# A change to a kernel

A Trainium2 kernel in raw Bass. Each change is traced through the code before it is run; then its result is given, and at the end why.

## The inputs

From the reference program:

~~~python
kernel_name = 'mk_gnn_preln_d1_gnn_r8_573406'
_drawn_inputs = setup_inputs
def setup_inputs(seed: int=0):
    np.random.seed(seed)
    _w = jnp.asarray
    def _rec_inputs():
        import jax
        import jax.numpy as jnp
        _gk = jax.random.key(seed)
        x = -0.000202 + 1 * jax.random.normal(jax.random.fold_in(_gk, 1), (6250, 128), jnp.float32)
        src = jax.random.randint(jax.random.fold_in(_gk, 2), (200000,), 0, 6250, jnp.int32)
        dst = jnp.minimum((6250 * jax.random.uniform(jax.random.fold_in(_gk, 3), (200000,)) ** 2.0).astype(jnp.int32), 49999)
        _o = jnp.argsort(dst, stable=True)
        src = src[_o]
        dst = dst[_o]
        edge_attr_128 = -5.16925e-05 + 1.00005 * jax.random.normal(jax.random.fold_in(_gk, 12), (200000, 128), jnp.float32)
        return (x, src, dst, edge_attr_128)
    x, src, dst, edge_attr_128 = _rec_inputs()
    def _L0_gnn_setup():
        import jax, jax.numpy as jnp
        import numpy as np
        C = 128
        N_NODES = 6250
        N_EDGES = 100000
        BN_EPS = 1e-05
        def batchnorm(h, w, b):
            mu = jnp.mean(h, axis=0)
            var = jnp.mean((h - mu) ** 2, axis=0)
            return (h - mu) * jax.lax.rsqrt(var + BN_EPS) * w + b
        key = jax.random.key(seed)
        ks = jax.random.split(key, 10)
        lim1 = 1.0 / np.sqrt(2 * C)
        lim2 = 1.0 / np.sqrt(2 * C)
        return {'x': jax.random.normal(ks[0], (N_NODES, C), dtype=jnp.float32), 'edge_index': jax.random.randint(ks[1], (2, N_EDGES), 0, N_NODES), 'edge_attr': jax.random.normal(ks[2], (N_EDGES, C), dtype=jnp.float32), 'u': jax.random.normal(ks[3], (256, C), dtype=jnp.float32), 'batch': jax.random.randint(ks[4], (N_NODES,), 0, 256), 'w1': jax.random.uniform(ks[5], (C, 2 * C), jnp.float32, -lim1, lim1), 'b1': jax.random.uniform(ks[6], (C,), jnp.float32, -lim1, lim1), 'bn1_w': jnp.ones((C,), jnp.float32), 'bn1_b': jnp.zeros((C,), jnp.float32), 'w2': jax.random.uniform(ks[7], (C, 2 * C), jnp.float32, -lim2, lim2), 'b2': jax.random.uniform(ks[8], (C,), jnp.float32, -lim2, lim2), 'bn2_w': jnp.ones((C,), jnp.float32), 'bn2_b': jnp.zeros((C,), jnp.float32)}
    _L0_gnn_all = _L0_gnn_setup()
    _L0_gnn_in = {k: v for k, v in _L0_gnn_all.items() if k in ('u', 'w1', 'b1', 'bn1_w', 'bn1_b', 'w2', 'b2', 'bn2_w', 'bn2_b')}
    del _L0_gnn_all
    return {'x': x, 'src': src, 'dst': dst, 'edge_attr_128': edge_attr_128, 'L0_gnn_u': _L0_gnn_in['u'], 'L0_gnn_w1': _L0_gnn_in['w1'], 'L0_gnn_b1': _L0_gnn_in['b1'], 'L0_gnn_bn1_w': _L0_gnn_in['bn1_w'], 'L0_gnn_bn1_b': _L0_gnn_in['bn1_b'], 'L0_gnn_w2': _L0_gnn_in['w2'], 'L0_gnn_b2': _L0_gnn_in['b2'], 'L0_gnn_bn2_w': _L0_gnn_in['bn2_w'], 'L0_gnn_bn2_b': _L0_gnn_in['bn2_b']}
def setup_inputs(seed=0):
    import zlib
    import numpy as np
    out = dict(_drawn_inputs(seed))
    spreads = {'L0_gnn_bn1_w': (1.0, 0.586),
     'L0_gnn_bn1_b': (0.0, 0.8),
     'L0_gnn_bn2_w': (1.0, 0.2),
     'L0_gnn_bn2_b': (0.0, 0.1)}
    factors = {'L0_gnn_b1': 8.0, 'L0_gnn_b2': 8.0}
    for name, (base, spread) in spreads.items():
        noise = np.random.default_rng([zlib.crc32(name.encode()), seed]).standard_normal(out[name].shape)
        drawn = base * np.exp(spread * noise) if base else spread * noise
        out[name] = jnp.asarray(drawn.astype(out[name].dtype))
    for name, factor in factors.items():
        out[name] = (out[name] * factor).astype(out[name].dtype)
    return out
~~~

## The kernel

This version passes the check below. Parts that the changes do not touch are left out, as marked.

~~~python
from contextlib import ExitStack
import concourse.bass as bass
from concourse import mybir
F32 = mybir.dt.float32
BF16 = mybir.dt.bfloat16
I32 = mybir.dt.int32
U32 = mybir.dt.uint32
ALU = mybir.AluOpType
ACT = mybir.ActivationFunctionType
AX_X = mybir.AxisListType.X
ds = bass.ds
P = 128
K = 4
GE = P * K
U = 12
H = 3
CU = U // H
EB = 6
NPS = 3
PU = U // 2
WIN = 48
WARM = 96
BANK = 512
LN_EPS = 1e-5
BN_EPS = 1e-5
LT = 7
def wait(eng, sem, value):
    if isinstance(value, int) and value <= 0:
        return
    eng.wait_ge(sem, value)
def norm(it, s, unroll):
    return it + s // unroll, s % unroll
def exists(it):
    return not (isinstance(it, int) and it < 0)
def gnn_kernel(nc, x, src, dst, edge_attr, w1, b1, bn1_w, bn1_b, w2, b2, bn2_w, bn2_b, out):
    N, C = x.shape
    E = edge_attr.shape[0]
    assert C == P
    NT = -(-N // P)
    NP = NT * P
    N_LAST = N - (NT - 1) * P
    LTURNS = NT // LT
    assert LTURNS * LT == NT
    FULL = E // GE
    TURNS = FULL // U
    SHORT = FULL - TURNS * U
    assert TURNS >= 3 and SHORT == EB and FULL % H == 0
    TAIL_ROWS = (E - FULL * GE) // K
    assert 0 < TAIL_ROWS < P and FULL * GE + TAIL_ROWS * K == E
    GROUPS = FULL + 1
    BLK = -(-GROUPS // P)
    B_ROWS = FULL - (BLK - 1) * P
    TAIL_E = TAIL_ROWS * K
    TAIL = (TURNS, SHORT)
    CHUNKS = FULL // H
    SWIN = BANK
    NWIN = -(-N // SWIN)
    TABLE = max(NWIN * SWIN, N + WIN)
    CH = BANK
    CHF = N // CH
    U3 = 2
    TURNS3 = CHF // U3
    assert TURNS3 * U3 == CHF and TURNS3 >= 3
    CH_TAIL = N - CHF * CH
    assert CH_TAIL <= P
    p_dram = nc.dram_tensor("p_table", [NP, C], F32, kind="Internal").ap()
    z_dram = nc.dram_tensor("z_edges", [CHUNKS + 1, P, H * GE], F32, kind="Internal").ap()
    base_dram = nc.dram_tensor("base_row_dram", [BLK * P], I32, kind="Internal").ap()
    with ExitStack() as ctx:
        def sb(name, shape, dt=F32):
            return ctx.enter_context(nc.sbuf_tensor(name, shape, dt))
        def sem(name):
            return ctx.enter_context(nc.semaphore(name))
        ps = ctx.enter_context(nc.psum_tensor("ps", [P, 8, BANK], F32))
        ident = sb("ident", [P, P])
        ones_bf = sb("ones_bf", [P, P], BF16)
        minus_half = sb("minus_half", [P, LT])
        minus_one = sb("minus_one", [P, LT])
        ln_eps = sb("ln_eps", [P, LT])
        iota = sb("iota", [P, SWIN])
        w1_sb = sb("w1_sb", [P, 2 * C])
        w2_sb = sb("w2_sb", [P, 2 * C])
        wT = sb("wT", [P, 4, C])
        b1_rows = sb("b1_rows", [P, C])
        vecs = sb("vecs", [P, 5])
        x_sb = sb("x_sb", [P, NT, C])
        hT = sb("hT", [P, NP])
        agg = sb("agg", [P, 2, TABLE])
        agg_flat = agg[:, :, :].rearrange("p a n -> p (a n)")
        src_idx = sb("src_idx", [P, GROUPS, K], I32)
        rel_dst = sb("rel_dst", [P, GROUPS, K])
        abs_dst = sb("abs_dst", [P, GROUPS, K])
        base_row = sb("base_row", [1, BLK * P], I32)
        flag = sb("flag", [1, 1], I32)
        IB = BLK * GE
        assert 5 * IB <= 2 * TABLE
        raw = [agg_flat[:, i * IB:(i + 1) * IB] for i in range(5)]
        src_raw = raw[0].bitcast(I32).rearrange("p (j e) -> p j e", j=BLK)
        dst_raw = raw[1].bitcast(I32).rearrange("p (j e) -> p j e", j=BLK)
        src_f, dst_f, rel_f = [r.rearrange("p (j e) -> p j e", j=BLK) for r in raw[2:5]]
        dmin = sb("dmin", [P, BLK])
        dmax = sb("dmax", [P, BLK])
        dspan = sb("dspan", [P, BLK])
        dspan1 = sb("dspan1", [P, 1])
        span_all = sb("span_all", [1, 1])
        base_i = sb("base_i", [P, BLK], I32)
        ln_st = sb("ln_st", [P, LT, 6])
        ln_mv = sb("ln_mv", [P, LT, 2])
        rstd = sb("rstd", [P, LT])
        ln_bias = sb("ln_bias", [P, LT])
        edge_buf = sb("edge_buf", [P, 2 * EB + U + 4, GE])
        e_buf = edge_buf[:, 0:EB, :]
        z_buf = edge_buf[:, EB:2 * EB, :]
        g_buf = edge_buf[:, 2 * EB:2 * EB + U, :]
        t_buf = edge_buf[:, 2 * EB + U:, :]
        zi_buf = edge_buf[:, 0:U, :]
        f_buf = g_buf[:, 0:6, :]
        m_buf = g_buf[:, 6:12, :]
        x_buf = t_buf
        idx_now = sb("idx_now", [P, U, K], I32)
        hot_bf = sb("hot_bf", [P, NPS, K, WIN], BF16)
        one_hot = sb("one_hot", [P, NPS, 2, K, WARM])
        win_sum = sb("win_sum", [P, 2, 2, WIN])
        stats = sb("stats", [P, GROUPS, 6])
        bn_mv = sb("bn_mv", [P, 2])
        bn_k = sb("bn_k", [P, 5])
        stats2 = sb("stats2", [P, CHF + 1, 6])
        bn2_mv = sb("bn2_mv", [P, 2])
        bn2_k = sb("bn2_k", [P, 5])
        h_st = e_buf[:, 0:2, :].rearrange("p a b -> p (a b)")[:, 0:LT * P]
        hT_st = e_buf[:, 2:4, :].rearrange("p a b -> p (a b)")[:, 0:LT * P]
        p_st = e_buf[:, 4:6, :].rearrange("p a b -> p (a b)")[:, 0:LT * P]
        x_cleared = sem("x_cleared")
        x_first = sem("x_first")
        x_in = sem("x_in")
        w_in = sem("w_in")
        vec_in = sem("vec_in")
        idx_cleared = sem("idx_cleared")
        src_in = sem("src_in")
        dst_in = sem("dst_in")
        ident_zero = sem("ident_zero")
        consts_ready = sem("consts_ready")
        w_turned = sem("w_turned")
        wT_ready = sem("wT_ready")
        idx_float = sem("idx_float")
        dminmax = sem("dminmax")
        rel_ready = sem("rel_ready")
        base_ready = sem("base_ready")
# ... lines 149 to 153 left out
        idx_turned = sem("idx_turned")
        idx_kept = sem("idx_kept")
        ln_step = sem("ln_step")
        ln_root = sem("ln_root")
        ln_ready = sem("ln_ready")
        h_ready = sem("h_ready")
        h_turned = sem("h_turned")
        hT_copied = sem("hT_copied")
        hT_saved = sem("hT_saved")
# ... lines 163 to 168 left out
        idx_copied = sem("idx_copied")
# ... lines 170 to 218 left out
        def count(it, s):
            return it * U + s
        edge_bank = [ps[:, b, :] for b in range(NPS)]
        z_bank = [ps[:, NPS + b, :] for b in range(NPS)]
        win_bank = [ps[:, 6 + b, :] for b in range(2)]
        def uses(it, s, depth):
            return it * (U // depth) + s // depth
        def edge_turns(eng, turn):
            turn(0, U)
            with eng.Fori(1, TURNS) as it:
                turn(it, U)
            turn(TURNS, SHORT)
        def node_turns(eng, turn, first=0, last=LTURNS):
            turn(first)
            with eng.Fori(first + 1, last) as it:
                turn(it)
        def load_indices(eng, raw_idx, ids, landed):
            b0 = (BLK - 1) * P * GE
            eng.dma_start(raw_idx[:, 0:BLK - 1, :], ids[0:b0].rearrange("(j g e) -> g j e", g=P, e=GE)).then_inc(landed, 16)
            eng.dma_start(raw_idx[0:B_ROWS, BLK - 1, :], ids[b0:FULL * GE].rearrange("(g e) -> g e", e=GE)).then_inc(landed, 16)
            eng.dma_start(raw_idx[B_ROWS:B_ROWS + 1, BLK - 1, 0:TAIL_E],
                          ids[FULL * GE:E].rearrange("(g e) -> g e", g=1)).then_inc(landed, 16)
            eng.dma_start(raw_idx[B_ROWS:B_ROWS + 1, BLK - 1, TAIL_E:GE],
                          ids[FULL * GE:FULL * GE + GE - TAIL_E].rearrange("(g e) -> g e", g=1)).then_inc(landed, 16)
        block = ctx.enter_context(nc.Block())
        @block.sync
        def _(sp):
            last_x = NT - 1
            sp.dma_start(x_sb[:, 0:LT, :], x[0:LT * P, :].rearrange("(t p) c -> p t c", p=P)).then_inc(x_first, 16)
            sp.dma_start(x_sb[:, LT:last_x, :], x[LT * P:last_x * P, :].rearrange("(t p) c -> p t c", p=P)).then_inc(x_in, 16)
            sp.wait_ge(x_cleared, 1)
            sp.dma_start(x_sb[0:N_LAST, last_x, :], x[last_x * P:N, :]).then_inc(x_in, 16)
            sp.wait_ge(idx_cleared, 2)
            load_indices(sp, dst_raw, dst, dst_in)
            for i, v in enumerate((bn1_w, bn1_b, b2, bn2_w, bn2_b)):
                sp.dma_start(vecs[:, i:i + 1], v.rearrange("(c o) -> c o", o=1)).then_inc(vec_in, 16)
            p_view = p_dram.rearrange("(n t p) c -> p n t c", p=P, t=LT)
            def turn_a(it):
                sp.wait_ge(p_added, it + 1)
                sp.dma_start(p_view[:, ds(it, 1), :, :].rearrange("p n t c -> p (n t) c"),
                             p_st.rearrange("p (t c) -> p t c", c=C)).then_inc(p_out, 16)
            node_turns(sp, turn_a)
            sp.wait_ge(p_out, 16 * LTURNS)
            sp.wait_ge(hT_saved, LTURNS)
            def load_edges(it, c):
                n = count(it, c * H)
                half = c % 2
                wait(sp, e_turned, n - EB + H)
                sp.dma_start(e_buf[:, half * H:(half + 1) * H, :], e_full[:, ds(n, H), :]).then_inc(e_in[half], 16)
            def store_z(it, c):
                half = c % 2
                wait(sp, z_saved, count(it, c * H + H))
                sp.dma_start(z_dram[ds(it * CU + c, 1), :, :].rearrange("n p f -> (n p) f"),
                             z_buf[:, half * H:(half + 1) * H, :].rearrange("p a b -> p (a b)")).then_inc(z_out[half], 16)
            def turn_b(it, groups, base_step=False):
                for c in range(groups // H):
                    load_edges(it, c)
                    if base_step and c == 1:
                        sp.wait_ge(base_ready, 1)
                        sp.dma_start(base_dram.rearrange("(j g) -> g j", g=P), base_i[:, :], allow_slow_non_contiguous=True).then_inc(base_out, 16)
                        sp.wait_ge(base_out, 16)
                        sp.dma_start(base_row[:, :], base_dram.rearrange("(o g) -> o g", o=1)).then_inc(base_in, 16)
                    before, slot = norm(it, c - 2, CU)
                    if exists(before):
                        store_z(before, slot)
# ... lines 284 to 297 left out
            def load_z(it, c):
                if isinstance(it, int) and it == 0 and c == 2:
                    sp.wait_ge(z_counted, GROUPS)
                wait(sp, elu_ready, (it - 1) * PU + -(-(c * H + H) // 2))
                sp.dma_start(zi_buf[:, c * H:(c + 1) * H, :].rearrange("p a b -> p (a b)"),
                             z_dram[ds(it * CU + c, 1), :, :].rearrange("n p f -> (n p) f")).then_inc(z_in[c], 16)
            def turn_c(it, groups):
                for c in range(groups // H):
                    load_z(it, c)
            sp.wait_ge(flag_ready, 1)
            wide = sp.value_load(flag[0:1, 0:1], min_val=0, max_val=N)
            with sp.If(wide < WIN):
                edge_turns(sp, turn_c)
                sp.wait_ge(elu_ready, (TURNS - 1) * PU + -(-(SHORT + 1) // 2))
                sp.dma_start(zi_buf[:, SHORT, 0:TAIL_E], z_dram[CHUNKS, :, 0:TAIL_E]).then_inc(z_in[SHORT // H], 16)
            with sp.Else():
                sp.wait_ge(z_counted, GROUPS)
                with sp.Fori(0, CHUNKS) as n:
                    for s in range(H):
                        sp.wait_ge(slow_elu, n * H + s + 1)
                        sp.dma_start(e_buf[:, 0, :], z_dram[ds(n, 1), :, s * GE:(s + 1) * GE].rearrange("n p f -> (n p) f")).then_inc(slow_in, 16)
                sp.wait_ge(slow_elu, FULL + 1)
                sp.dma_start(e_buf[:, 0, 0:TAIL_E], z_dram[CHUNKS, :, 0:TAIL_E]).then_inc(slow_in, 16)
            def store_res(it, s):
                wait(sp, res_ready, it * U3 + s + 1)
                sp.dma_start(out_full[:, ds(it * U3 + s, 1), :, :].rearrange("p n t c -> p (n t) c"),
                             z_buf[:, 2 + s, :].rearrange("p (t c) -> p t c", c=C)).then_inc(res_out[s], 16)
            with sp.Fori(0, TURNS3) as it:
                for s in range(U3):
                    store_res(it, s)
            sp.wait_ge(res_ready, CHF + 1)
            sp.dma_start(out[CHF * CH:N, :], z_buf[0:CH_TAIL, 2, 0:C]).then_inc(res_out[0], 16)
            sp.wait_ge(res_out[0], 16 * (TURNS3 + 1))
            sp.wait_ge(res_out[1], 16 * TURNS3)
        @block.gpsimd
        def _(pool):
            pool.memset(src_raw[:, BLK - 1, :], 0).then_inc(idx_cleared, 1)
            pool.memset(dst_raw[:, BLK - 1, :], 0).then_inc(idx_cleared, 1)
            pool.memset(x_sb[:, NT - 1, :], 0.0).then_inc(x_cleared, 1)
            pool.memset(ident[:, :], 0.0).then_inc(ident_zero, 1)
            pool.memset(ones_bf[:, :], 1.0).then_inc(consts_ready, 1)
            for const, value in ((minus_half, -0.5), (minus_one, -1.0), (ln_eps, LN_EPS)):
                pool.memset(const[:, :], value).then_inc(consts_ready, 1)
            pool.iota(iota[:, :], [[1, SWIN]], base=0, channel_multiplier=0,
                      allow_small_or_imprecise_dtypes=True).then_inc(consts_ready, 1)
            pool.wait_ge(ident_zero, 1)
            pool.affine_select(out=ident[:, :], in_=ident[:, :], compare_op=ALU.not_equal, fill=1.0,
                               base=0, pattern=[[-1, P]], channel_multiplier=1).then_inc(consts_ready, 1)
            pool.wait_ge(consts_ready, 6)
            def turn_a(it):
                pool.wait_ge(ln_step, (it + 1) * LT)
                wait(pool, h_ready, it)
                pool.tensor_tensor(rstd[:, :], ln_mv[:, :, 1], ln_eps[:, :], ALU.add).then_inc(ln_root, 1)
                pool.wait_ge(ln_root, 3 * it + 1)
                pool.tensor_tensor(rstd[:, :], rstd[:, :], minus_half[:, :], ALU.pow).then_inc(ln_root, 1)
                pool.wait_ge(ln_root, 3 * it + 2)
                pool.tensor_tensor(ln_bias[:, :], ln_mv[:, :, 0], rstd[:, :], ALU.mult).then_inc(ln_root, 1)
                pool.wait_ge(ln_root, 3 * it + 3)
                pool.tensor_tensor(ln_bias[:, :], ln_bias[:, :], minus_one[:, :], ALU.mult).then_inc(ln_ready, 1)
            node_turns(pool, turn_a)
            def take_indices(it, c, n):
                for s in range(c * H, c * H + H):
                    wait(pool, g_in[s], 16 * K * it)
                pool.tensor_copy(idx_now[:, c * H:c * H + n, :], src_idx[:, ds(count(it, c * H), n), :]).then_inc(idx_copied, 1)
            def gather(s, rows):
                for k in range(K):
                    pool.indirect_dma_start(
                        out=g_buf[0:rows, s, k * C:(k + 1) * C], out_offset=None,
                        in_=p_dram[:, :],
                        in_offset=bass.IndirectOffsetOnAxis(ap=idx_now[0:rows, s, k:k + 1].bitcast(U32), axis=0),
                    ).then_inc(g_in[s], 16)
            def turn_b(it, groups):
                for c in range(groups // H):
                    pool.wait_ge(idx_copied, it * CU + c + 1)
                    wait(pool, z_ready, count(it - 1, c * H + H))
                    if isinstance(it, int) and it == TURNS and c == groups // H - 1:
                        take_indices(TURNS, c + 1, 1)
                    else:
                        take_indices(*norm(it, c + 1, CU), H)
                    for s in range(c * H, c * H + H):
                        gather(s, P)
            take_indices(0, 0, H)
            pool.wait_ge(p_out, 16 * LTURNS)
            edge_turns(pool, turn_b)
            pool.wait_ge(idx_copied, CHUNKS + 1)
            pool.wait_ge(z_ready, count(TURNS - 1, SHORT + 1))
            gather(SHORT, TAIL_ROWS)
            pool.wait_ge(bn_step, 1)
            pool.tensor_scalar(bn_k[:, 0:1], bn_mv[:, 1:2], BN_EPS, None, ALU.add).then_inc(bn_root, 1)
            pool.wait_ge(bn_root, 1)
            pool.tensor_tensor(bn_k[:, 0:1], bn_k[:, 0:1], minus_half[:, 0:1], ALU.pow).then_inc(bn_root, 1)
            def line(it, q, groups, cols):
                m = it * PU + q
                for c in sorted({2 * q // H, (2 * q + groups - 1) // H}):
                    pool.wait_ge(z_in[c], 16 * (it + 1))
                wait(pool, elu_turned, m - NPS + 1)
            def line_now(it, q, groups, cols):
                f = q % NPS * 2
                pool.tensor_scalar(f_buf[:, f:f + 2, :].rearrange("p a b -> p (a b)")[:, 0:cols],
                                   zi_buf[:, 2 * q:2 * q + 2, :].rearrange("p a b -> p (a b)")[:, 0:cols],
                                   bn_k[:, 1:2], bn_k[:, 4:5], ALU.mult, ALU.add).then_inc(lin_ready, 1)
            def add_window(it, s):
                n = count(it, s)
                base = pool.value_load(base_row[0:1, ds(n, 1)], min_val=0, max_val=N - 1)
                wait(pool, win_copied, it * PU + s // 2 + 1)
                wait(pool, win_added, n)
                table = agg[:, 0, ds(base, WIN)]
                pool.tensor_tensor(table, table, win_sum[:, s // 2 % 2, s % 2, :], ALU.add).then_inc(win_added, 1)
            def turn_c(it, groups):
                for q in range(groups // 2):
# ... lines 408 to 438 left out
            pool.wait_ge(bn_step, 6)
            pool.tensor_scalar(bn2_k[:, 0:1], bn2_mv[:, 1:2], BN_EPS, None, ALU.add).then_inc(bn_root, 1)
            pool.wait_ge(bn_root, 3)
            pool.tensor_tensor(bn2_k[:, 0:1], bn2_k[:, 0:1], minus_half[:, 0:1], ALU.pow).then_inc(bn_root, 1)
        @block.tensor
        def _(pe):
            pe.wait_ge(consts_ready, 6)
            pe.wait_ge(w_in, 32)
            for i, w in enumerate((w1_sb, w2_sb)):
                for j in range(2):
                    last = pe.transpose(ps[:, 6, (2 * i + j) * C:(2 * i + j + 1) * C], w[:, j * C:(j + 1) * C], ident[:, :])
            last.then_inc(w_turned, 1)
            def turn_indices(what, ready, value, first):
                pe.wait_ge(ready, value)
                for n in range(first, first + BLK):
                    if n == 1:
                        pe.wait_ge(wT_ready, 1)
                    if n >= 2:
                        pe.wait_ge(idx_kept, n - 1)
                    for k in range(K):
                        last = pe.transpose(ps[:, 7 - n % 2, k * P:(k + 1) * P], what[:, n - first, k:GE:K], ident[:, :])
                    last.then_inc(idx_turned, 1)
# ... lines 461 to 463 left out
            pe.wait_ge(wT_ready, 1)
            def turn_a(it):
                pe.wait_ge(h_ready, it + 1)
                wait(pe, hT_copied, it)
                for t in range(LT):
                    last = pe.transpose(tr_bank[:, t * P:(t + 1) * P], h_st[:, t * P:(t + 1) * P], ident[:, :])
                last.then_inc(h_turned, 1)
                pe.wait_ge(hT_copied, it + 1)
                wait(pe, p_added, it)
                for t in range(LT):
                    last = pe.matmul(p_bank[:, t * P:(t + 1) * P], hT_st[:, t * P:(t + 1) * P], wT[:, 0, :], start=True, stop=True)
                last.then_inc(p_product, 1)
# ... lines 476 to 478 left out
            pe.wait_ge(span_step, 2)
            pe.wait_ge(idx_kept, 3 * BLK)
            pe.transpose(ps[0:1, 6, 0:P], dspan1[:, 0:1], ident[:, :]).then_inc(span_turned, 1)
            pe.wait_ge(p_added, LTURNS)
            pe.wait_ge(flag_ready, 1)
            def turn_edges(it, s, rows):
                n = count(it, s)
                if s % H == 0:
                    pe.wait_ge(e_in[s // H % 2], 16 * (uses(it, s, EB) + 1))
                wait(pe, eT_ready, n - NPS + 1)
                for k in range(K):
                    last = pe.transpose(edge_bank[s % NPS][:, k * rows:(k + 1) * rows],
                                        e_buf[0:rows, s % EB, k * C:(k + 1) * C], ident[0:rows, 0:rows])
                last.then_inc(e_turned, 1)
            def product(it, s, rows):
                n = count(it, s)
                bank = z_bank[s % NPS]
                pe.wait_ge(eT_ready, n + 1)
                wait(pe, z_saved, n - NPS + 1)
                pe.matmul(bank[:, 0:K * rows], wT[:, 1, :], t_buf[:, s % NPS, 0:K * rows], start=True, stop=False)
                pe.wait_ge(g_in[s], 16 * K * (it + 1))
                for k in range(K):
                    last = pe.matmul(bank[:, k * rows:(k + 1) * rows], g_buf[0:rows, s, k * C:(k + 1) * C],
                                     ident[0:rows, 0:rows], start=False, stop=(k == K - 1))
                last.then_inc(z_ready, 1)
            def window_counts(it, s, rows):
                n = count(it, s)
                pe.wait_ge(cnt_hot, n + 1)
                wait(pe, cnt_added, n)
                for k in range(K):
                    last = pe.matmul(win_bank[s % 2][:, 0:WIN], ones_bf[0:rows, :], hot_bf[0:rows, s % NPS, k, :],
                                     start=(k == 0), stop=(k == K - 1))
                last.then_inc(cnt_ready, 1)
            def turn_b(it, groups):
                for s in range(groups):
                    if isinstance(it, int) and it == TURNS and s == groups - 1:
                        turn_edges(*TAIL, TAIL_ROWS)
                    else:
                        turn_edges(*norm(it, s + 1, U), P)
                    window_counts(it, s, P)
                    product(it, s, P)
# ... lines 520 to 526 left out
            def turn_elu(it, q, groups, rows):
                m = it * PU + q
                f = q % NPS * 2
                pe.wait_ge(elu_ready, m + 1)
                wait(pe, elu_edges, m - 2 + 1)
                for g in range(groups):
                    for k in range(K):
                        last = pe.transpose(pair_bank[q % 2][0:rows, g, k * C:(k + 1) * C],
                                            f_buf[:, f + g, k * rows:(k + 1) * rows], ident[:, :])
                last.then_inc(elu_turned, 1)
            def windows(it, q, groups, rows):
                m = it * PU + q
                pe.wait_ge(elu_edges, m + 1)
                pe.wait_ge(hot_ready, m + 1)
                wait(pe, win_copied, m - 2 + 1)
                for g in range(groups):
                    for k in range(K):
                        last = pe.matmul(ps[:, 4 + q % 2 * 2 + g, 0:WARM], m_buf[0:rows, q % NPS * 2 + g, k * C:(k + 1) * C],
                                         one_hot[0:rows, q % NPS, g, k, :], start=(k == 0), stop=(k == K - 1))
                last.then_inc(win_ready, 1)
            def turn_c(it, groups):
                for q in range(groups // 2):
                    turn_elu(it, q, 2, P)
                    before, slot = norm(it, q - 1, PU)
                    if exists(before):
                        windows(before, slot, 2, P)
# ... lines 553 to 582 left out
            def node_product(it, s, cols):
                n = it * U3 + s
                pe.wait_ge(mean_ready, n + 1)
                wait(pe, y_kept, n - 1)
                cs = ds(n * CH, cols)
                pe.matmul(edge_bank[s][:, 0:cols], wT[:, 2, :], hT[:, cs], start=True, stop=False)
                pe.matmul(edge_bank[s][:, 0:cols], wT[:, 3, :], t_buf[:, s, 0:cols], start=False, stop=True).then_inc(y_ready, 1)
            def turn_nodes(it, s, cols):
                n = it * U3 + s
                pe.wait_ge(yelu_ready, n + 1)
                wait(pe, res_ready, n - 1)
                for t in range(-(-cols // P)):
                    rows = min(P, cols - t * P)
                    last = pe.transpose(z_bank[s][0:rows, t * C:(t + 1) * C], g_buf[:, 2 + s, t * P:t * P + rows], ident[:, :])
                last.then_inc(yelu_turned, 1)
            for step in (node_product, turn_nodes):
                for s in range(U3):
                    step(0, s, CH)
                with pe.Fori(1, TURNS3) as it:
                    for s in range(U3):
                        step(it, s, CH)
                step(TURNS3, 0, CH_TAIL)
        @block.scalar
        def _(act):
            act.dma_start(w1_sb[:, :], w1).then_inc(w_in, 16)
            act.dma_start(w2_sb[:, :], w2).then_inc(w_in, 16)
            act.wait_ge(idx_cleared, 1)
            load_indices(act, src_raw, src, src_in)
            act.dma_start(b1_rows[:, :], b1.partition_broadcast(P)).then_inc(vec_in, 16)
            def keep_indices(kept, first):
                for n in range(first, first + BLK):
                    j = n - first
                    act.wait_ge(idx_turned, n + 1)
                    size = min(P, GROUPS - j * P)
                    act.activation(kept[:, j * P:j * P + size, :].rearrange("p g k -> p k g"),
                                   ps[:, 7 - n % 2, :].rearrange("p (k g) -> p k g", k=K)[:, :, 0:size], ACT.Copy).then_inc(idx_kept, 1)
            keep_indices(src_idx, 0)
            tr_bank = ps[:, 0:2, :].rearrange("p a b -> p (a b)")
            def rectify(it):
                act.wait_ge(ln_ready, it + 1)
                wait(act, h_turned, it)
                for t in range(LT):
                    last = act.activation(h_st[:, t * P:(t + 1) * P], x_sb[:, ds(it * LT + t, 1), :].rearrange("p n c -> p (n c)"),
                                          ACT.Relu, bias=ln_bias[:, t:t + 1], scale=rstd[:, t:t + 1])
                last.then_inc(h_ready, 1)
            def copy_hT(it):
                act.wait_ge(h_turned, it + 1)
                wait(act, p_product, it)
                wait(act, hT_saved, it)
                act.activation(hT_st, tr_bank[:, 0:LT * P], ACT.Copy).then_inc(hT_copied, 1)
            def save_hT(it):
                act.wait_ge(hT_copied, it + 1)
                act.activation(hT[:, ds(it * LT * P, LT * P)], hT_st, ACT.Copy).then_inc(hT_saved, 1)
            def turn_a(it):
                rectify(it)
                save_hT(it - 1)
                copy_hT(it)
            rectify(0)
            copy_hT(0)
            node_turns(act, turn_a, first=1)
            save_hT(LTURNS - 1)
            keep_indices(rel_dst, BLK)
            keep_indices(abs_dst, 2 * BLK)
            def keep_eT(it, s, rows):
                n = count(it, s)
                act.wait_ge(e_turned, n + 1)
                wait(act, z_ready, n - NPS + 1)
                act.activation(t_buf[:, s % NPS, 0:K * rows], edge_bank[s % NPS][:, 0:K * rows], ACT.Copy).then_inc(eT_ready, 1)
            def keep_z(it, s, rows):
                n = count(it, s)
                act.wait_ge(z_ready, n + 1)
                if s % H == 0:
                    wait(act, z_out[s // H % 2], 16 * uses(it, s, EB))
                wait(act, z_counted, n - EB + 1)
                act.activation(z_buf[:, s % EB, 0:K * rows], z_bank[s % NPS][:, 0:K * rows], ACT.Copy).then_inc(z_saved, 1)
            def turn_b(it, groups):
                for s in range(groups):
                    keep_eT(it, s, P)
                    before, slot = norm(it, s - 1, U)
                    if exists(before):
                        keep_z(before, slot, P)
# ... lines 664 to 667 left out
            def exponent(it, q, groups, cols):
                m = it * PU + q
                for c in sorted({2 * q // H, (2 * q + groups - 1) // H}):
                    act.wait_ge(z_in[c], 16 * (it + 1))
                wait(act, elu_ready, m - 2 + 1)
                x = q % 2 * 2
                act.activation(x_buf[:, x:x + 2, :].rearrange("p a b -> p (a b)")[:, 0:cols],
                               zi_buf[:, 2 * q:2 * q + 2, :].rearrange("p a b -> p (a b)")[:, 0:cols], ACT.Exp,
                               bias=bn_k[:, 3:4], scale=bn_k[:, 1:2]).then_inc(exp_ready, 1)
            def keep_elu(it, q, groups, rows):
                m = it * PU + q
                act.wait_ge(elu_turned, m + 1)
                wait(act, win_ready, m - NPS + 1)
                f = q % NPS * 2
                b = q % 2 * 2
                act.activation(m_buf[0:rows, f:f + groups, :], ps[0:rows, b:b + groups, :], ACT.Copy).then_inc(elu_edges, 1)
            def turn_c(it, groups):
                for q in range(groups // 2):
                    exponent(it, q, 2, 2 * GE)
                    before, slot = norm(it, q - 1, PU)
                    if exists(before):
                        keep_elu(before, slot, 2, P)
# ... lines 690 to 698 left out
            with act.Else():
                def slow_group(n, rows):
                    act.wait_ge(slow_in, 16 * (n + 1))
                    act.activation(t_buf[:, 0, 0:K * rows], e_buf[:, 0, 0:K * rows], ACT.Exp,
                                   bias=bn_k[:, 3:4], scale=bn_k[:, 1:2]).then_inc(slow_exp, 1)
                    act.wait_ge(slow_turned, n + 2)
                    act.wait_ge(slow_win, n * NWIN + 1)
                    act.activation(g_buf[0:rows, 0, :], edge_bank[0][0:rows, :], ACT.Copy).then_inc(slow_edges, 1)
                with act.Fori(0, FULL) as n:
                    slow_group(n, P)
                slow_group(FULL, TAIL_ROWS)
            def keep_y(it, s, cols):
                n = it * U3 + s
                act.wait_ge(y_ready, n + 1)
                act.activation(hT[:, ds(n * CH, cols)], edge_bank[s][:, 0:cols], ACT.Identity, bias=vecs[:, 2:3]).then_inc(y_kept, 1)
            def node_exponent(it, s, cols):
                n = it * U3 + s
                wait(act, yelu_ready, n - 1)
                act.activation(t_buf[:, s, 0:cols], hT[:, ds(n * CH, cols)], ACT.Exp,
                               bias=bn2_k[:, 3:4], scale=bn2_k[:, 1:2]).then_inc(yexp_ready, 1)
            for step in (keep_y, node_exponent):
                if step is node_exponent:
                    act.wait_ge(bn2_ready, 1)
                for s in range(U3):
                    step(0, s, CH)
                with act.Fori(1, TURNS3) as it:
                    for s in range(U3):
                        step(it, s, CH)
                step(TURNS3, 0, CH_TAIL)
        @block.vector
        def _(dve):
            dve.wait_ge(w_turned, 1)
            dve.tensor_copy(wT[:, :, :].rearrange("p a b -> p (a b)"), ps[:, 6, :]).then_inc(wT_ready, 1)
            dve.wait_ge(src_in, 64)
            dve.tensor_copy(src_f, src_raw).then_inc(idx_float, 1)
            p_bank = ps[:, 2:4, :].rearrange("p a b -> p (a b)")
            def layer_statistics(it):
                wait(dve, ln_ready, it)
                for t in range(LT):
                    dve.bn_stats(ln_st[:, t, :], x_sb[:, ds(it * LT + t, 1), :].rearrange("p n c -> p (n c)"))
                dve.drain()
                for t in range(LT):
                    dve.bn_aggr(ln_mv[:, t, :], ln_st[:, t, :]).then_inc(ln_step, 1)
            def node_table(it):
                dve.wait_ge(p_product, it + 1)
                wait(dve, p_out, 16 * it)
                dve.tensor_tensor(p_st.rearrange("p (t c) -> p t c", c=C), p_bank[:, 0:LT * P].rearrange("p (t c) -> p t c", c=C),
                                  b1_rows[:, :].unsqueeze(1).to_broadcast([P, LT, C]), ALU.add).then_inc(p_added, 1)
            def turn_a(it):
                layer_statistics(it + 1)
                node_table(it)
            dve.wait_ge(x_first, 16)
            layer_statistics(0)
            dve.wait_ge(vec_in, 16 * 6)
            dve.wait_ge(x_in, 32)
            node_turns(dve, turn_a, last=LTURNS - 1)
            node_table(LTURNS - 1)
            dve.wait_ge(dst_in, 64)
            dve.tensor_copy(dst_f, dst_raw).then_inc(idx_float, 1)
            dve.wait_ge(idx_float, 2)
            dve.tensor_reduce(dmin[:, :], dst_f, AX_X, ALU.min).then_inc(dminmax, 1)
            dve.tensor_reduce(dmax[:, :], dst_f, AX_X, ALU.max).then_inc(dminmax, 1)
            dve.wait_ge(dminmax, 2)
            for j in range(BLK):
                dve.tensor_scalar(rel_f[:, j, :], dst_f[:, j, :], dmin[:, j:j + 1], None, ALU.subtract).then_inc(rel_ready, 1)
            dve.tensor_copy(base_i[:, :], dmin[:, :]).then_inc(base_ready, 1)
            dve.tensor_tensor(dspan[:, :], dmax[:, :], dmin[:, :], ALU.subtract).then_inc(span_step, 1)
            dve.wait_ge(span_step, 1)
            dve.tensor_reduce(dspan1[:, :], dspan[:, :], AX_X, ALU.max).then_inc(span_step, 1)
            dve.wait_ge(span_turned, 1)
            dve.tensor_reduce(span_all[:, :], ps[0:1, 6, 0:P], AX_X, ALU.max).then_inc(span_step, 1)
            dve.wait_ge(span_step, 3)
            dve.tensor_copy(flag[:, :], span_all[:, :]).then_inc(flag_ready, 1)
            dve.wait_ge(idx_kept, 3 * BLK)
            dve.memset(agg_flat, 0.0).then_inc(cnt_added, 1)
            dve.memset(one_hot[:, :, :, :, :].rearrange("p n g k w -> p (n g k w)"), 0.0).then_inc(hot_cleared, 1)
            dve.wait_ge(hot_cleared, 1)
            dve.wait_ge(base_in, 16)
            def statistics(it, s, rows):
                n = count(it, s)
                dve.wait_ge(z_saved, n + 1)
                dve.bn_stats(stats[:, ds(n, 1), :].rearrange("p n f -> p (n f)"), z_buf[:, s % EB, 0:K * rows]).then_inc(z_counted, 1)
            def hot(matrix, n, groups, rows):
                return dve.tensor_tensor(
                    matrix,
                    rel_dst[0:rows, ds(n, groups), :].rearrange("p n k -> p (n k)").unsqueeze(2).to_broadcast([rows, groups * K, WIN]),
                    iota[0:rows, 0:WIN].unsqueeze(1).to_broadcast([rows, groups * K, WIN]),
                    ALU.is_equal)
            def count_hot(it, s, rows):
                n = count(it, s)
                wait(dve, cnt_ready, n - NPS + 1)
                hot(hot_bf[0:rows, s % NPS, :, :], n, 1, rows).then_inc(cnt_hot, 1)
            def add_counts(it, s):
                n = count(it, s)
                base = dve.value_load(base_row[0:1, ds(n, 1)], min_val=0, max_val=N - 1)
                dve.wait_ge(cnt_ready, n + 1)
                dve.wait_ge(cnt_added, n + 1)
                table = agg[:, 1, ds(base, WIN)]
                dve.tensor_tensor(table, table, win_bank[s % 2][:, 0:WIN], ALU.add).then_inc(cnt_added, 1)
            def turn_b(it, groups):
                for s in range(groups):
                    count_hot(it, s, P)
                    before, slot = norm(it, s - 1, U)
                    if exists(before):
                        add_counts(before, slot)
                        statistics(before, slot, P)
# ... lines 805 to 809 left out
            statistics(*TAIL, TAIL_ROWS)
            def bn_constants(mv, k, weight, bias, first, root):
                dve.wait_ge(bn_root, root)
                dve.tensor_tensor(k[:, 1:2], k[:, 0:1], weight, ALU.mult).then_inc(bn_step, 1)
                dve.wait_ge(bn_step, first + 1)
                dve.tensor_tensor(k[:, 2:3], mv[:, 0:1], k[:, 1:2], ALU.mult).then_inc(bn_step, 1)
                dve.wait_ge(bn_step, first + 2)
                dve.tensor_tensor(k[:, 3:4], bias, k[:, 2:3], ALU.subtract).then_inc(bn_step, 1)
                dve.wait_ge(bn_step, first + 3)
                dve.tensor_scalar(k[:, 4:5], k[:, 3:4], 1.0, None, ALU.add).then_inc(bn_step, 1)
                dve.wait_ge(bn_step, first + 4)
            dve.wait_ge(z_counted, GROUPS)
            dve.bn_aggr(bn_mv[:, :], stats[:, :, :].rearrange("p n f -> p (n f)")).then_inc(bn_step, 1)
            bn_constants(bn_mv, bn_k, vecs[:, 0:1], vecs[:, 1:2], 1, 2)
            dve.engine_nop().then_inc(bn1_ready, 1)
            def elu(it, q, cols):
                m = it * PU + q
                f = q % NPS * 2
                x = q % 2 * 2
                line = f_buf[:, f:f + 2, :].rearrange("p a b -> p (a b)")[:, 0:cols]
                dve.wait_ge(lin_ready, m + 1)
                dve.wait_ge(exp_ready, m + 1)
                dve.scalar_tensor_tensor(out=line, in0=x_buf[:, x:x + 2, :].rearrange("p a b -> p (a b)")[:, 0:cols],
                                         scalar=1.0, in1=line, op0=ALU.min, op1=ALU.max).then_inc(elu_ready, 1)
            def sum_hot(it, q, groups, rows):
                m = it * PU + q
                wait(dve, win_ready, m - NPS + 1)
                hot(one_hot[0:rows, q % NPS, 0:groups, :, 0:WIN].rearrange("p g k w -> p (g k) w"),
                    count(it, 2 * q), groups, rows).then_inc(hot_ready, 1)
            def copy_windows(it, q, groups):
                m = it * PU + q
                dve.wait_ge(win_ready, m + 1)
                wait(dve, win_added, 2 * (m - 1))
                b = 4 + q % 2 * 2
                dve.tensor_copy(win_sum[:, q % 2, 0:groups, :], ps[:, b:b + groups, 0:WIN]).then_inc(win_copied, 1)
            def turn_c(it, groups):
                for q in range(groups // 2):
                    elu(it, q, 2 * GE)
                    before, slot = norm(it, q - 2, PU)
                    if exists(before):
                        copy_windows(before, slot, 2)
                    sum_hot(it, q, 2, P)
# ... lines 852 to 859 left out
            with dve.Else():
# ... lines 861 to 865 left out
                def slow_group(n, rows):
# ... lines 867 to 869 left out
                    dve.wait_ge(slow_turned, n + 1)
                    dve.tensor_scalar(line, e_buf[:, 0, 0:K * rows], bn_k[:, 1:2], bn_k[:, 4:5], ALU.mult, ALU.add).then_inc(slow_lin, 1)
                    dve.wait_ge(slow_lin, n + 1)
                    dve.wait_ge(slow_exp, n + 1)
                    dve.scalar_tensor_tensor(out=line, in0=t_buf[:, 0, 0:K * rows], scalar=1.0, in1=line,
                                             op0=ALU.min, op1=ALU.max).then_inc(slow_elu, 1)
                    dve.tensor_copy(now, abs_dst[:, ds(n, 1), :].rearrange("p n k -> p (n k)")).then_inc(slow_dst, 1)
                    with dve.Fori(0, NWIN) as w:
                        step = n * NWIN + w
# ... lines 879 to 886 left out
                        table = agg[:, :, ds(w * SWIN, SWIN)]
                        dve.tensor_tensor(table, table, ps[:, 6:8, :], ALU.add).then_inc(slow_added, 1)
                        dve.wait_ge(slow_added, step + 2)
                with dve.Fori(0, FULL) as n:
                    slow_group(n, P)
                slow_group(FULL, TAIL_ROWS)
            def mean(it, s, cols):
# ... lines 894 to 902 left out
                dve.wait_ge(mean_step, 3 * n + 3)
                dve.tensor_tensor(t_buf[:, s, 0:cols], dif, cnt, ALU.mult).then_inc(mean_ready, 1)
            def node_statistics(it, s, cols):
                n = it * U3 + s
                dve.wait_ge(y_kept, n + 1)
                dve.bn_stats(stats2[:, ds(n, 1), :].rearrange("p n f -> p (n f)"), hT[:, ds(n * CH, cols)]).then_inc(y_counted, 1)
            def node_elu(it, s, cols):
                n = it * U3 + s
                line = g_buf[:, 2 + s, 0:cols]
                wait(dve, yelu_turned, n - 1)
                dve.tensor_scalar(line, hT[:, ds(n * CH, cols)], bn2_k[:, 1:2], bn2_k[:, 4:5], ALU.mult, ALU.add).then_inc(ylin_ready, 1)
                dve.wait_ge(ylin_ready, n + 1)
                dve.wait_ge(yexp_ready, n + 1)
                dve.scalar_tensor_tensor(out=line, in0=t_buf[:, s, 0:cols], scalar=1.0, in1=line,
                                         op0=ALU.min, op1=ALU.max).then_inc(yelu_ready, 1)
            def residual(it, s, cols):
                n = it * U3 + s
                tiles = -(-cols // P)
                rows = min(P, cols)
                dve.wait_ge(yelu_turned, n + 1)
                wait(dve, res_out[s], 16 * it)
                dve.scalar_tensor_tensor(out=z_buf[0:rows, 2 + s, 0:tiles * C], in0=z_bank[s][0:rows, 0:tiles * C], scalar=-1.0,
                                         in1=x_sb[0:rows, ds(n * (CH // P), tiles), :].rearrange("p t c -> p (t c)"),
                                         op0=ALU.add, op1=ALU.add).then_inc(res_ready, 1)
            dve.wait_ge(agg_done, 1)
            for first, second in ((mean, node_statistics), (node_elu, residual)):
# ... lines 929 to 944 left out
_INS = ["x", "src", "dst", "edge_attr_128", "L0_gnn_w1", "L0_gnn_b1", "L0_gnn_bn1_w", "L0_gnn_bn1_b",
        "L0_gnn_w2", "L0_gnn_b2", "L0_gnn_bn2_w", "L0_gnn_bn2_b"]
def kernel(**inputs):
# ... lines 948 to 953 left out
    for name in _INS:
        a = _np.ascontiguousarray(inputs[name])
        arrays[f"in_{name}"] = a
        args.append(nc.dram_tensor(f"in_{name}", a.shape, _mybir.dt.from_np(a.dtype), kind="ExternalInput").ap())
    shape = inputs["x"].shape
    args.append(nc.dram_tensor("out_0", shape, _mybir.dt.float32, kind="ExternalOutput").ap())
# ... lines 960 to 963 left out
~~~

## The check

Each version is built for the chip and then run in the instruction-level simulator with its race detector on. The run must end, and the outputs must be finite and agree with the reference within bounds. A version can fail by a data race, a semaphore race, a deadlock, NaN or inf, wrong values, a read of memory that it has not written, or a refusal by the build. The simulator fills memory that was never written with NaN and refuses most reads of bytes that still belong to an earlier tile.

## Change 1, to the kernel above

~~~diff
--- before.py
+++ after.py
@@ -74,9 +74,7 @@
         ps = ctx.enter_context(nc.psum_tensor("ps", [P, 8, BANK], F32))
         ident = sb("ident", [P, P])
         ones_bf = sb("ones_bf", [P, P], BF16)
-        minus_half = sb("minus_half", [P, LT])
-        minus_one = sb("minus_one", [P, LT])
-        ln_eps = sb("ln_eps", [P, LT])
+        minus_half = sb("minus_half", [P, NT])
         iota = sb("iota", [P, SWIN])
         w1_sb = sb("w1_sb", [P, 2 * C])
         w2_sb = sb("w2_sb", [P, 2 * C])
@@ -104,10 +102,6 @@
         dspan1 = sb("dspan1", [P, 1])
         span_all = sb("span_all", [1, 1])
         base_i = sb("base_i", [P, BLK], I32)
-        ln_st = sb("ln_st", [P, LT, 6])
-        ln_mv = sb("ln_mv", [P, LT, 2])
-        rstd = sb("rstd", [P, LT])
-        ln_bias = sb("ln_bias", [P, LT])
         edge_buf = sb("edge_buf", [P, 2 * EB + U + 4, GE])
         e_buf = edge_buf[:, 0:EB, :]
         z_buf = edge_buf[:, EB:2 * EB, :]
@@ -130,6 +124,9 @@
         h_st = e_buf[:, 0:2, :].rearrange("p a b -> p (a b)")[:, 0:LT * P]
         hT_st = e_buf[:, 2:4, :].rearrange("p a b -> p (a b)")[:, 0:LT * P]
         p_st = e_buf[:, 4:6, :].rearrange("p a b -> p (a b)")[:, 0:LT * P]
+        ln_st = g_buf[:, 0, 0:NT * 6].rearrange("p (t f) -> p t f", f=6)
+        ln_mv = g_buf[:, 1, 0:NT * 2].rearrange("p (t f) -> p t f", f=2)
+        rstd, ln_bias, ln_eps, minus_one = [g_buf[:, 2, i * NT:(i + 1) * NT] for i in range(4)]
         x_cleared = sem("x_cleared")
         x_first = sem("x_first")
         x_in = sem("x_in")
@@ -232,6 +229,7 @@
             turn(first)
             with eng.Fori(first + 1, last) as it:
                 turn(it)
+        LN_PARTS = ((0, LT), (LT, NT))
         def load_indices(eng, raw_idx, ids, landed):
             b0 = (BLK - 1) * P * GE
             eng.dma_start(raw_idx[:, 0:BLK - 1, :], ids[0:b0].rearrange("(j g e) -> g j e", g=P, e=GE)).then_inc(landed, 16)
@@ -336,25 +334,24 @@
             pool.memset(x_sb[:, NT - 1, :], 0.0).then_inc(x_cleared, 1)
             pool.memset(ident[:, :], 0.0).then_inc(ident_zero, 1)
             pool.memset(ones_bf[:, :], 1.0).then_inc(consts_ready, 1)
-            for const, value in ((minus_half, -0.5), (minus_one, -1.0), (ln_eps, LN_EPS)):
-                pool.memset(const[:, :], value).then_inc(consts_ready, 1)
+            for const, value in ((minus_half[:, :], -0.5), (minus_one, -1.0), (ln_eps, LN_EPS)):
+                pool.memset(const, value).then_inc(consts_ready, 1)
             pool.iota(iota[:, :], [[1, SWIN]], base=0, channel_multiplier=0,
                       allow_small_or_imprecise_dtypes=True).then_inc(consts_ready, 1)
             pool.wait_ge(ident_zero, 1)
             pool.affine_select(out=ident[:, :], in_=ident[:, :], compare_op=ALU.not_equal, fill=1.0,
                                base=0, pattern=[[-1, P]], channel_multiplier=1).then_inc(consts_ready, 1)
             pool.wait_ge(consts_ready, 6)
-            def turn_a(it):
-                pool.wait_ge(ln_step, (it + 1) * LT)
-                wait(pool, h_ready, it)
-                pool.tensor_tensor(rstd[:, :], ln_mv[:, :, 1], ln_eps[:, :], ALU.add).then_inc(ln_root, 1)
-                pool.wait_ge(ln_root, 3 * it + 1)
-                pool.tensor_tensor(rstd[:, :], rstd[:, :], minus_half[:, :], ALU.pow).then_inc(ln_root, 1)
-                pool.wait_ge(ln_root, 3 * it + 2)
-                pool.tensor_tensor(ln_bias[:, :], ln_mv[:, :, 0], rstd[:, :], ALU.mult).then_inc(ln_root, 1)
-                pool.wait_ge(ln_root, 3 * it + 3)
-                pool.tensor_tensor(ln_bias[:, :], ln_bias[:, :], minus_one[:, :], ALU.mult).then_inc(ln_ready, 1)
-            node_turns(pool, turn_a)
+            for i, (t0, t1) in enumerate(LN_PARTS):
+                n = t1 - t0
+                pool.wait_ge(ln_step, t1)
+                pool.tensor_tensor(rstd[:, t0:t1], ln_mv[:, t0:t1, 1], ln_eps[:, 0:n], ALU.add).then_inc(ln_root, 1)
+                pool.wait_ge(ln_root, 3 * i + 1)
+                pool.tensor_tensor(rstd[:, t0:t1], rstd[:, t0:t1], minus_half[:, 0:n], ALU.pow).then_inc(ln_root, 1)
+                pool.wait_ge(ln_root, 3 * i + 2)
+                pool.tensor_tensor(ln_bias[:, t0:t1], ln_mv[:, t0:t1, 0], rstd[:, t0:t1], ALU.mult).then_inc(ln_root, 1)
+                pool.wait_ge(ln_root, 3 * i + 3)
+                pool.tensor_tensor(ln_bias[:, t0:t1], ln_bias[:, t0:t1], minus_one[:, 0:n], ALU.mult).then_inc(ln_ready, 1)
             def take_indices(it, c, n):
                 for s in range(c * H, c * H + H):
                     wait(pool, g_in[s], 16 * K * it)
@@ -619,28 +616,24 @@
             keep_indices(src_idx, 0)
             tr_bank = ps[:, 0:2, :].rearrange("p a b -> p (a b)")
             def rectify(it):
-                act.wait_ge(ln_ready, it + 1)
                 wait(act, h_turned, it)
                 for t in range(LT):
                     last = act.activation(h_st[:, t * P:(t + 1) * P], x_sb[:, ds(it * LT + t, 1), :].rearrange("p n c -> p (n c)"),
-                                          ACT.Relu, bias=ln_bias[:, t:t + 1], scale=rstd[:, t:t + 1])
+                                          ACT.Relu, bias=ln_bias[:, ds(it * LT + t, 1)], scale=rstd[:, ds(it * LT + t, 1)])
                 last.then_inc(h_ready, 1)
             def copy_hT(it):
                 act.wait_ge(h_turned, it + 1)
                 wait(act, p_product, it)
                 wait(act, hT_saved, it)
                 act.activation(hT_st, tr_bank[:, 0:LT * P], ACT.Copy).then_inc(hT_copied, 1)
-            def save_hT(it):
-                act.wait_ge(hT_copied, it + 1)
-                act.activation(hT[:, ds(it * LT * P, LT * P)], hT_st, ACT.Copy).then_inc(hT_saved, 1)
             def turn_a(it):
                 rectify(it)
-                save_hT(it - 1)
                 copy_hT(it)
-            rectify(0)
-            copy_hT(0)
-            node_turns(act, turn_a, first=1)
-            save_hT(LTURNS - 1)
+            act.wait_ge(ln_ready, 1)
+            turn_a(0)
+            act.wait_ge(ln_ready, 2)
+            with act.Fori(1, LTURNS) as it:
+                turn_a(it)
             keep_indices(rel_dst, BLK)
             keep_indices(abs_dst, 2 * BLK)
             def keep_eT(it, s, rows):
@@ -729,30 +722,32 @@
         def _(dve):
             dve.wait_ge(w_turned, 1)
             dve.tensor_copy(wT[:, :, :].rearrange("p a b -> p (a b)"), ps[:, 6, :]).then_inc(wT_ready, 1)
-            dve.wait_ge(src_in, 64)
-            dve.tensor_copy(src_f, src_raw).then_inc(idx_float, 1)
             p_bank = ps[:, 2:4, :].rearrange("p a b -> p (a b)")
             def layer_statistics(it):
-                wait(dve, ln_ready, it)
                 for t in range(LT):
-                    dve.bn_stats(ln_st[:, t, :], x_sb[:, ds(it * LT + t, 1), :].rearrange("p n c -> p (n c)"))
+                    dve.bn_stats(ln_st[:, ds(it * LT + t, 1), :].rearrange("p n f -> p (n f)"), x_sb[:, ds(it * LT + t, 1), :].rearrange("p n c -> p (n c)"))
+            def aggregate(t0, t1):
                 dve.drain()
-                for t in range(LT):
+                for t in range(t0, t1):
                     dve.bn_aggr(ln_mv[:, t, :], ln_st[:, t, :]).then_inc(ln_step, 1)
             def node_table(it):
+                dve.wait_ge(hT_copied, it + 1)
+                dve.tensor_copy(hT[:, ds(it * LT * P, LT * P)], hT_st).then_inc(hT_saved, 1)
                 dve.wait_ge(p_product, it + 1)
                 wait(dve, p_out, 16 * it)
                 dve.tensor_tensor(p_st.rearrange("p (t c) -> p t c", c=C), p_bank[:, 0:LT * P].rearrange("p (t c) -> p t c", c=C),
                                   b1_rows[:, :].unsqueeze(1).to_broadcast([P, LT, C]), ALU.add).then_inc(p_added, 1)
-            def turn_a(it):
-                layer_statistics(it + 1)
-                node_table(it)
             dve.wait_ge(x_first, 16)
             layer_statistics(0)
+            aggregate(*LN_PARTS[0])
+            dve.wait_ge(src_in, 64)
+            dve.tensor_copy(src_f, src_raw).then_inc(idx_float, 1)
+            dve.wait_ge(x_in, 32)
+            with dve.Fori(1, LTURNS) as it:
+                layer_statistics(it)
+            aggregate(*LN_PARTS[1])
             dve.wait_ge(vec_in, 16 * 6)
-            dve.wait_ge(x_in, 32)
-            node_turns(dve, turn_a, last=LTURNS - 1)
-            node_table(LTURNS - 1)
+            node_turns(dve, node_table)
             dve.wait_ge(dst_in, 64)
             dve.tensor_copy(dst_f, dst_raw).then_inc(idx_float, 1)
             dve.wait_ge(idx_float, 2)
~~~

### Trace

1. The hunks in order.
- Tiles: `minus_half` widens to [P, NT]; `minus_one`, `ln_eps`, `ln_st`, `ln_mv`, `rstd`, `ln_bias` stop being tensors.
- Those six become views of `g_buf` slots 0, 1 and 2.
- `LN_PARTS = ((0, LT), (LT, NT))` is added.
- Pool: memset targets change; the per-turn LN loop becomes two parts on `ln_step`, `ln_root`, `ln_ready`, and `wait(pool, h_ready, it)` goes.
- Act: `rectify` uses `ds` columns for bias and scale; its `ln_ready` wait moves out; `save_hT` goes.
- DVE: the `src_f` copy moves after the first statistics; statistics run for all tiles before `node_table`; the `hT` copy and `hT_saved` come here.

2. Shapes. N = 6250 gives NT = 49, LT = 7, LTURNS = 7. `g_buf` is 12 slots of 512 floats. `ln_st` takes 49·6 = 294 floats of slot 0, `ln_mv` takes 98 of slot 1, and the four vectors take 4·49 = 196 of slot 2. All fit and none overlap. The tensor budget loses 336 bytes per partition and gains 168, so space shrinks.

3. Is each new name written before its first read? Pool memsets `minus_half[:, :]`, `minus_one` and `ln_eps`, each 49 columns, then waits `pool.wait_ge(consts_ready, 6)`. The increments are 1 (ones) + 3 + 1 (iota) + 1 (select) = 6, so all have completed. Part 1 reads `ln_eps[:, 0:42]`, inside 49. Later `minus_half[:, 0:1]` is still valid.

4. `ln_st` and `ln_mv`. `layer_statistics(0)` writes rows 0 to 6; `aggregate(0, 7)` drains and then makes 7 increments of `ln_step`. The Fori over 1 to 6 writes rows 7 to 13, then up to 42 to 48; `aggregate(7, 49)` drains and adds 42, to 49. The Trainium skill says a same-engine read-after-write on VectorE needs more than program order, and that an explicit drain waits for the engine to go idle. The drain stands between every `bn_stats` and the `bn_aggr` that reads it.

5. Pool's two parts. Part 0 waits 7, part 1 waits 49, matching step 4. Each part makes three `ln_root` increments: add, pow, mult. Part 0 waits 1, 2, 3; part 1 waits 4, 5, 6. `ln_ready` ends at 2. Each dependent pair has a wait between it.

6. Does the dropped `h_ready` wait expose `rstd` or `ln_bias`? It guarded a 7-column buffer rewritten every turn. Now part 1 writes columns 7 to 48 while act in turn 0 reads `ds(0 + t, 1)`, columns 0 to 6. The columns are disjoint, and `act.wait_ge(ln_ready, 2)` stands before the loop that reads 7 to 48. At it = 3, t = 2 the column is 23; at it = 6, t = 6 it is 48, the last.

7. Are the new bias and scale operands legal? Each is a [P, 1] fp32 SBUF operand starting on an element boundary; only the offset now comes from a register inside the loop. The Trainium skill allows per-partition pointer scale and bias, and does not say whether their address may come from a register. The input `x_sb[:, ds(...)]` of the same instruction already has such an address, but that is a tensor operand. No printed line refuses the form; it remains a residual doubt.

8. `x_sb` reads. Statistics of tiles 0 to 6 follow `x_first`; `dve.wait_ge(x_in, 32)` precedes tiles 7 to 48. Act reads tiles 0 to 6 after `ln_ready` 1, which follows `x_first`, and the rest after `ln_ready` 2, which follows `x_in`. Tile 48 was memset before its load through `x_cleared`, so its spare rows are zero and the epsilon keeps the power finite.

9. `hT_st` hand-over. Act writes it in `copy_hT(it)` after `h_turned` it+1, `p_product` it and `hT_saved` it. DVE in `node_table(it)` waits `hT_copied` it+1, copies 896 columns to `hT`, and increments `hT_saved`.
- it = 0: no `hT_saved` wait; DVE copies `hT` columns 0 to 895; `hT_saved` = 1.
- it = 3: act needs `hT_saved` 3, given by `node_table(2)` before its own `p_product` wait.
- it = 6: DVE writes columns 5376 to 6271, the end of NP = 6272; `hT_saved` = 7.
PE reads the same `hT_st` after `hT_copied`, and act's next overwrite waits `p_product`, so both readers are covered.

10. Is there a cycle? DVE turn 0 waits `hT_copied` 1, which needs act's `rectify(0)`, `ln_ready` 1 and the kept source indices. Act first waits `idx_turned`, which needs `idx_float` 1, and DVE makes that after `x_first`, `aggregate` and `src_in`. `src_in` is issued by act ahead of its waits, and `x_first` is sp's first DMA. Then DVE waits `x_in`, whose sp side needs only `x_cleared`, an early Pool memset. `ln_ready` 2 needs `ln_step` 49, which DVE reaches before any `node_table`. PE's `p_product` needs `hT_copied` and `p_added`, both one turn behind. The PE call for `src_f` lies in left-out lines 461 to 463; only the time of its signal moved, not its value. No edge points back.

11. PSUM. Transposes into banks 0 and 1 wait `hT_copied` it, after act's read. Matmuls into banks 2 and 3 wait `p_added` it, after DVE's read. The new DVE copy is SBUF to SBUF, so it touches no bank.

12. The riskiest alias: gathers overwrite `g_buf` slots 0 to 2. Pool first executes `pool.wait_ge(p_out, 16 * LTURNS)`, that is 112. Backwards: `p_out` follows `p_added` 7, then `p_product` 7, `hT_copied` 7, `h_turned` 7 and `h_ready` 7, which is the last activation reading `rstd` and `ln_bias`. `ln_ready` 2 lies before it, so Pool's reads of `ln_eps`, `minus_one` and `ln_mv` are complete, and `ln_step` 49 with the drain closes `ln_st`. The only gather-side call before that wait, `take_indices(0, 0, H)`, writes `idx_now`. Thus every use of the views is over.

13. Later users of `hT` and of `e_buf`. sp loads edges into `e_buf`, which holds `hT_st`, only after `sp.wait_ge(hT_saved, LTURNS)`, now counting DVE's reads. PE reads `hT` in `node_product` much later, and it has passed `e_in`, which follows that sp wait, so DVE's `hT` writes are ordered before it. Act's `keep_y` rewrites `hT` only after `y_ready`. Parts of `mean`, `slow_group` and `turn_c` are left out and are not touched by the diff.

14. Weighing. The counts (consts 6, `ln_step` 49, `ln_root` 6, `ln_ready` 2, `hT_saved` 7) all agree, no wait cycle exists, and each removed wait has a replacement. The riskiest new access is the LN scratch in `g_buf`, closed by Pool's wait on `p_out`; the remaining doubt is the register-offset scale and bias of step 7. The forecast is a pass.

Verdict before the run: it passes the check (chance of passing: 84 in 100).

### Result

The version failed with a data race.

~~~text
RaceCondition: Single-core race (core 0)
READ(src_idx) without proper synchronization with prior op WRITE(src_idx) which is Activation instruction #8, but this READ is only synchronized with Activation instructions through #0.
Prior Instruction I-2859 : ACT Activation wait:S[idx_turned]>=1 out=[dt.int32@src_idx_set:[[1564, 128], [1, 4], [4, 128]]] in=[dt.float32@ps_set+3584:[[4096, 128], [1, 512]], 0, 1, 0] func=ActivationFunctionType.Copy  update:S[idx_kept]++1
Current Instruction I-374 :  PL TensorCopy out=[dt.int32@idx_now_set:[[48, 128], [1, 12]]] in=[dt.int32@src_idx_set:[[1564, 128], [1, 12]]]  update:S[idx_copied]++1
~~~

## Trying a fix

The message names Pool's `tensor_copy` from `src_idx` to `idx_now`: 12 integers, so `H` groups of `K` indices, the call `take_indices(0, 0, H)`. The prior write is the first activation of `keep_indices(src_idx, 0)`, the one waiting `idx_turned` 1; Pool is ordered only through Activation instruction #0. Pool's old `turn_a` waited `h_ready` up to `LTURNS - 1`; Act raises that after keeping the source indices. The change dropped it, and step 6 weighed it for `rstd` and `ln_bias` only. The new parts wait on DVE's `ln_step` and Pool's own `ln_root`, and the `p_out` wait comes after the copy. A repair must order all `BLK` writes before this first read, which also covers later `take_indices` calls. `idx_kept` counts those writes; restoring `h_ready` would tie the LN parts to Act's turns again.

~~~diff
--- before.py
+++ after.py
@@ -374,4 +374,5 @@
                     for s in range(c * H, c * H + H):
                         gather(s, P)
+            pool.wait_ge(idx_kept, BLK)
             take_indices(0, 0, H)
             pool.wait_ge(p_out, 16 * LTURNS)
~~~

GROUPS is 391, so `BLK` is 4 and the first four `idx_kept` increments are exactly the `src_idx` writes. The later eight come from Act after those, so the wait is not ambiguous. Act, PE and DVE reach the fourth without needing Pool's gathers, so no cycle appears. No space is added. The remaining risk is a second lost ordering hidden behind this stop, or the register-offset scale and bias; a pass is likely. Chance of passing: 88 in 100.

The patched version passed the check.

The run confirms that `pool.wait_ge(idx_kept, BLK)` closes the race; the patched version was not run on a chip. The patch cures the fault and keeps both LN parts. It waits for four blocks where the first copy reads groups 0 to 2, so a count of 1 would order that copy, and the repair did not have to order all `BLK` writes; later copies also follow the `p_out` wait. That PE reaches the fourth source block rests on its call for `src_f` in left-out lines 461 to 463; the run, which ended, bears it out. Moving the first copy behind that wait is another place to mend.

## Why change 1 failed

Engines are independent, and unsynchronized access to the same memory is a real hazard, as the Trainium skill's architecture page states. Between engines, order exists only along a chain of waits.

Before the change there were two such chains. One was the `h_ready` wait. The other ran through `ln_step`: DVE's later `layer_statistics` calls came after `node_table`, whose `p_product` wait leads back to ACT. The change ended the second as well, since DVE now makes all 49 `ln_step` increments before any `node_table`.

The order is missing on a chip too: stale `src_idx` would drive wrong gathers. How often Pool would win there was not measured.

The trace in hindsight. Step 12 stopped short. Its conclusion about the `g_buf` views holds, but it passed over `take_indices(0, 0, H)` with the remark that it "writes `idx_now`" and never asked what it reads: `src_idx[:, ds(count(it, c * H), n), :]`.

Step 6 asked only what the deleted wait did for `rstd` and `ln_bias`. Listing Pool's remaining waits before that copy (`ident_zero`, `consts_ready`, `ln_step`, `ln_root`) and following each to its producer would have shown that none passes through ACT's `keep_indices(src_idx, 0)`.

Step 14's "each removed wait has a replacement" is therefore false.

Step 10 also misstates one order: `p_product` needs `hT_copied` at it + 1, the same turn; only `p_added` is one behind. It also says that `src_in` is issued by act ahead of its waits, but `act.wait_ge(idx_cleared, 1)` stands before those loads; it needs only an early Pool memset. Neither slip hides a cycle.

The doubt in step 7 about register-offset bias and scale is settled for this check: the patched version keeps those operands and passed.

To carry over. When a wait is removed from an engine, check every later read and write on that engine, and on engines that wait on it, up to a wait that covers the same work of the producer, since the wait may have ordered buffers other than the one it seems to guard.
